# A change to a kernel

A Trainium2 kernel in raw Bass. Each change is traced through the code before it is run; then its result is given, and at the end why.

## The inputs

From the reference program:

~~~python
kernel_name = 'mk_perceiver_d4_seqx_r8_5e0c7f'
~~~

The reference program's inputs, by name, type and shape:

~~~text
x: float32 [128, 32, 128]
ctx_2048: float32 [128, 257, 256]
mask_BxS2_if0: int32 [128, 257]
L0_xattn_W_in: float32 [128, 128]
L0_xattn_b_in: float32 [128]
L0_xattn_g_res: float32 [128]
L0_xattn_g_init: float32 [256]
L0_attn_Wq: float32 [128, 128]
L0_attn_Wk: float32 [128, 32]
L0_attn_Wv: float32 [128, 32]
L0_attn_Wo: float32 [128, 128]
L0_ffn_w_q: float32 [128, 2048]
L0_ffn_bn_gamma: float32 [2048]
L0_ffn_bn_beta: float32 [2048]
L0_ffn_keys: float32 [8, 32, 2, 128]
L0_ffn_down_embed: float32 [1024, 128]
L0_ffn_up_embed: float32 [1024, 128]
L1_xattn_w_qkv: float32 [384, 128]
L1_xattn_w_proj: float32 [128, 128]
L1_xattn_b_proj: float32 [128]
L1_attn_W_in: float32 [128, 512]
L1_attn_conv_w: float32 [256, 1, 4]
L1_attn_W_x: float32 [256, 32]
L1_attn_W_dt: float32 [16, 256]
L1_attn_b_dt: float32 [256]
L1_attn_W_Bp: float32 [16, 256]
L1_attn_D_param: float32 [256]
L1_attn_W_out: float32 [256, 128]
L1_ffn_W_fc: float32 [512, 128]
L1_ffn_ln_w: float32 [512]
L1_ffn_ln_b: float32 [512]
L1_ffn_W_proj: float32 [128, 512]
L2_xattn_Wq: float32 [128, 1024]
L2_xattn_Wkv: float32 [256, 2048]
L2_xattn_null_kv: float32 [2, 64]
L2_xattn_Wout: float32 [1024, 128]
L2_xattn_ln_scale: float32 [128]
L2_xattn_ln_bias: float32 [128]
L2_attn_Wq: float32 [128, 128]
L2_attn_bq: float32 [128]
L2_attn_Wk: float32 [128, 128]
L2_attn_bk: float32 [128]
L2_attn_Wv: float32 [128, 128]
L2_attn_bv: float32 [128]
L2_attn_temperature: float32 [16, 1, 1]
L2_ffn_w1: float32 [512, 128]
L2_ffn_b1: float32 [512]
L2_ffn_w2: float32 [128, 512]
L2_ffn_b2: float32 [128]
L3_xattn_W_in: float32 [128, 128]
L3_xattn_b_in: float32 [128]
L3_xattn_g_res: float32 [128]
L3_xattn_g_init: float32 [256]
L3_attn_Wf: float32 [128, 1, 1]
L3_attn_Wi: float32 [128, 1, 1]
L3_attn_Wh: float32 [128, 1, 1]
L3_ffn_W_lin: float32 [128, 128]
L3_ffn_b_lin: float32 [128]
L3_ffn_gate_w: float32 [8, 128]
L3_ffn_left: float32 [8, 128, 4]
L3_ffn_right: float32 [8, 4, 128]
~~~

## The kernel

This version passes the check below. Parts that the changes do not touch are left out, as marked.

~~~python
from contextlib import ExitStack
import concourse.bass as bass
import numpy as np
from concourse import mybir
F32 = mybir.dt.float32
BF16 = mybir.dt.bfloat16
I32 = mybir.dt.int32
U32 = mybir.dt.uint32
ALU = mybir.AluOpType
ACT = mybir.ActivationFunctionType
X = mybir.AxisListType.X
XY = mybir.AxisListType.XY
ds = bass.ds
B, SEQ, D = 128, 32, 128
CTX, CD = 257, 256
P = 128
BT = P // SEQ
TILES = B * SEQ // P
HEADS = 16
G = 4
# ... lines 21 to 41 left out
    scale = 1.0 / np.sqrt(hd)
# ... lines 43 to 46 left out
    lag = np.where((k >= j) & (k // SEQ == j // SEQ), k - j, 0)
# ... lines 48 to 52 left out
        self.nc, self.dram, self.sems = nc, dram, []
# ... lines 54 to 60 left out
        self.psum = ctx.enter_context(nc.psum_tensor("psum", [P, 8, 512], F32))
    def c(self, name):
        return self.const[:, CONST_AT[name]:CONST_AT[name] + CONST_WIDTHS[name]]
    def sem(self, name):
        handle = self.nc.alloc_semaphore(name=name)
        self.sems.append(handle)
        return handle
# ... lines 68 to 72 left out
    def __init__(self, core, stage, name, S, bank, transposed=True, rms=False, pack=1):
        nc = core.nc
        self.core, self.nc, self.S, self.bank, self.rms, self.pack = core, nc, S, bank, rms, pack
        sb = lambda n, w: stage.enter_context(nc.sbuf_tensor(f"{name}_front_{n}_sb", [P, S, w], F32))
# ... lines 77 to 79 left out
            self.xnT = sb("xnT", P)
        self.moments, self.rstd_done, self.normed, self.turned, self.xnT_done = (
            core.sem(f"{name}_front_{n}") for n in ("moments", "rstd_done", "normed", "turned", "xnT_done"))
    def streams(self, only):
        return range(self.S) if only is None else range(only, only + 1)
    def dve_moments(self, dve, n, only=None):
        dve.drain()
        for s in self.streams(only):
            self.nc.vector.bn_stats(self.stats[:, s, :], self.core.x[:, ds(n + s, 1), :])
        dve.drain()
        for s in self.streams(only):
            self.nc.vector.bn_aggr(self.mv[:, s, :], self.stats[:, s, :]).then_inc(self.moments, 1)
    def pool_rstd(self, pool, n, only=None):
        streams = self.streams(only)
        lo, hi, count = streams[0], streams[-1] + 1, len(streams)
        var = self.mv[:, lo:hi, 1:2]
        column = lambda k: self.var[:, lo:hi, k:k + 1]
        spread_s = lambda t: t[:, :].rearrange("p (s a) -> p s a", a=1).to_broadcast([P, count, 1])
        eps, half = spread_s(self.core.eps), spread_s(self.core.half)
        pool.wait_ge(self.moments, n + hi)
        self.nc.gpsimd.tensor_tensor(column(0), var, eps, ALU.add)
        if self.rms:
            pool.drain()
            self.nc.gpsimd.tensor_tensor(column(1), column(0), eps, ALU.mult)
            pool.drain()
            self.nc.gpsimd.tensor_tensor(column(0), column(1), var, ALU.add)
        pool.drain()
        self.nc.gpsimd.tensor_tensor(self.rstd[:, lo:hi, :], column(0), half, ALU.pow).then_inc(self.rstd_done, count)
    def dve_normalise(self, dve, n, only=None):
        for s in self.streams(only):
            dve.wait_ge(self.rstd_done, n + s + 1)
            self.nc.vector.tensor_scalar(self.xn[:, s, :], self.core.x[:, ds(n + s, 1), :], self.mv[:, s, 0:1],
                                         self.rstd[:, s, :], ALU.subtract, ALU.mult).then_inc(self.normed, 1)
    def pe_transpose(self, pe, n, only=None):
        for s in self.streams(only):
            pe.wait_ge(self.normed, n + s + 1)
            self.nc.tensor.transpose(self.bank(s)[:, 0:P], self.xn[:, s, :],
                                     self.core.c("ident")).then_inc(self.turned, 1)
    def act_copy(self, act, n, only=None):
# ... lines 119 to 123 left out
def load(eng, items, sem):
    for dst, src in items:
        eng.dma_start(dst, src).then_inc(sem, 16)
    return 16 * len(items)
def add_to_x(core, t, update):
    return core.nc.vector.tensor_tensor(core.x[:, ds(t, 1), :], core.x[:, ds(t, 1), :], update, ALU.add)
def over_steps(eng, steps, step):
    with eng.Fori(0, steps - 1) as it:
        step(it, True)
    step(steps - 1, False)
# ... lines 134 to 143 left out
    nc, dram = core.nc, core.dram
    LOADS = 4
    with ExitStack() as st:
        sb = lambda n, shape, dt=F32: st.enter_context(nc.sbuf_tensor(f"start_{n}", shape, dt))
# ... lines 148 to 161 left out
        halves = sb("halves", [P, TILES])
# ... lines 163 to 259 left out
def depool_cross(core, name):
    nc, dram = core.nc, core.dram
    S, PACK = 8, 4
    with ExitStack() as st:
        sb = lambda n, shape, dt=F32: st.enter_context(nc.sbuf_tensor(f"{name}_{n}", shape, dt))
# ... lines 265 to 271 left out
        front = Front(core, st, name, S, lambda s: core.psum[:, s // PACK, s % PACK * P:s % PACK * P + P], rms=True,
                      pack=PACK)
        out = lambda u: core.psum[:, 2 + u, :].rearrange("p (s d) -> p s d", d=D)
        w_in, w_done, copied, patch_done, x_b_done, out_done, added = (core.sem(f"{name}_{n}") for n in (
            "w_in", "w_done", "copied", "patch_done", "x_b_done", "out_done", "added"))
        block = st.enter_context(nc.Block())
        U = S // PACK
# ... lines 279 to 288 left out
            def step(it, more):
                for u in range(U):
                    pool.wait_ge(out_done, it * U + u + 1)
                    nc.gpsimd.tensor_tensor(patch[:, 4 * u:4 * u + 4, :], core.ctx_n[:, ds(it * S + 4 * u, PACK), :], g4,
                                            ALU.mult).then_inc(patch_done, 1)
                for u in range(U):
                    pool.wait_ge(added, it * U + u + 1)
                    nc.gpsimd.tensor_tensor(x_b[:, 4 * u:4 * u + 4, :], core.x[:, ds(it * S + 4 * u, PACK), :], b4,
                                            ALU.add).then_inc(x_b_done, 1)
                if more:
                    front.pool_rstd(pool, (it + 1) * S)
# ... lines 300 to 312 left out
            def step(it, more):
                if more:
                    front.dve_moments(dve, (it + 1) * S)
                    dve.wait_ge(front.turned, (it + 1) * S)
                    front.dve_normalise(dve, (it + 1) * S)
                for u in range(U):
                    dve.wait_ge(out_done, (it + 1) * U + u + 1)
                    x = core.x[:, ds(it * S + 4 * u, PACK), :]
                    dve.wait_ge(x_b_done, it * U + u + 1)
                    nc.vector.tensor_tensor(x, x_b[:, 4 * u:4 * u + 4, :], out(u), ALU.add).then_inc(added, 1)
# ... lines 323 to 347 left out
    nc, dram = core.nc, core.dram
    W = 4
    with ExitStack() as st:
        sb = lambda n, shape, dt=F32: st.enter_context(nc.sbuf_tensor(f"{name}_{n}", shape, dt))
# ... lines 352 to 366 left out
        front = Front(core, st, name, W, bank_a)
# ... lines 368 to 389 left out
            def step(t, j, live):
                if live(3):
                    normalise(t - 3, (j - 3) % W)
                if live(-1):
                    front.pool_rstd(pool, t + 1 - (j + 1) % W, only=(j + 1) % W)
                if live(1):
                    mask(t - 1, (j - 1) % W)
# ... lines 397 to 400 left out
            def turn_copy(t, s):
                act.wait_ge(turned, t + 1)
                nc.scalar.copy(probT[:, s, :, :], bank_a(s).rearrange("p (b w) -> p b w", b=BT)).then_inc(probT_done, 1)
# ... lines 404 to 413 left out
            def step(t, j, live):
                if live(0):
                    front.act_copy(act, t - j, only=j)
                if live(3):
                    turn_copy(t - 3, (j - 3) % W)
                if live(0):
                    v_copy(t, j)
                if live(3):
                    mix_copy(t - 3, (j - 3) % W)
                if live(2):
                    exp(t - 2, (j - 2) % W)
# ... lines 425 to 475 left out
            def project(t, s):
                pe.wait_ge(front.xnT_done, t + 1)
                for f in range(4):
                    nc.tensor.matmul(bank_b(s)[:, f * P:(f + 1) * P], w_qk[:, f, :], front.xnT[:, s, :], start=True, stop=True)
                for b in range(BT):
                    for g in range(G):
                        last = nc.tensor.matmul(bank_a(s)[32 * g:32 * g + 32, b * 32:(b + 1) * 32],
                                                front.xnT[:, s, b * 32:(b + 1) * 32], w_v[:, g, :], start=True, stop=True)
                last.then_inc(projected, 1)
# ... lines 485 to 490 left out
            def turn(t, s):
                pe.wait_ge(normal, t + 1)
                for b in range(BT):
                    last = nc.tensor.transpose(bank_a(s)[:, b * P:(b + 1) * P],
                                               prob[:, s, b * G:(b + 1) * G, :].rearrange("p g k -> p (g k)"), core.c("ident"))
                last.then_inc(turned, 1)
# ... lines 497 to 508 left out
            def step(t, j, live):
                if live(0):
                    if live(4):
                        pe.wait_ge(added, t - 3)
                    front.pe_transpose(pe, t - j, only=j)
                if live(3):
                    turn(t - 3, (j - 3) % W)
                if live(0):
                    project(t, j)
                if live(3):
                    mix(t - 3, (j - 3) % W)
                    out(t - 3, (j - 3) % W)
                if live(1):
                    score(t - 1, (j - 1) % W)
            pe.wait_ge(w_in, 16 * (2 + G))
            pipelined(pe, W, -1, 4, step)
def product_key_experts(core, name):
    nc, dram = core.nc, core.dram
    H, K, TOP, KG = 8, 32, 8, 16
    E = K * K
    with ExitStack() as outer:
        keep = lambda n, shape, dt=F32: outer.enter_context(nc.sbuf_tensor(f"{name}_{n}", shape, dt))
# ... lines 531 to 536 left out
        S, RING = 2, 4
        sb = keep
# ... lines 539 to 545 left out
        bias = sb("bias", [P, S, H])
# ... lines 547 to 558 left out
        front = Front(core, outer, f"{name}2", S, lambda s: core.psum[:, 7, 0:P])
# ... lines 560 to 635 left out
        def _(dve):
# ... lines 637 to 641 left out
            def tops(s, groups):
                for g in groups:
                    ins = nc.vector.max(top[:, s, g, :], sims[:, s, g, :])
# ... lines 645 to 760 left out
def query_keys(core, name, w_sim, b_sim, down, up, experts_in):
    nc, dram = core.nc, core.dram
    S, KG, K = 4, 16, 32
    TOKENS = B * SEQ
    with ExitStack() as st:
        sb = lambda n, shape, dt=F32: st.enter_context(nc.sbuf_tensor(f"{name}_keys_{n}", shape, dt))
# ... lines 767 to 780 left out
        halves = sb("halves", [P, KG])
        front = Front(core, st, f"{name}1", S, None, transposed=False)
# ... lines 783 to 803 left out
        def _(dve):
# ... lines 805 to 818 left out
            for k in range(4):
                ins = nc.vector.tensor_tensor(spread_w[:, k * 512:(k + 1) * 512], w_q[:, k * 512:(k + 1) * 512],
# ... lines 821 to 871 left out
def context_attention(core, name):
    nc, dram = core.nc, core.dram
    KEYS = CTX + SEQ
    scale = 8 ** -0.5
    with ExitStack() as outer:
        keep = lambda n, shape, dt=F32: outer.enter_context(nc.sbuf_tensor(f"{name}_{n}", shape, dt))
# ... lines 878 to 883 left out
        w_in, v_sent = core.sem(f"{name}_w_in"), core.sem(f"{name}_v_sent")
# ... lines 885 to 987 left out
        def _(act):
            def exps(t, b):
                for g in range(G):
                    act.wait_ge(maxed, (t * BT + b) * G + g + 1)
                    ins = nc.scalar.activation(prob[:, b % 2, g, :], scores(g), ACT.Exp, bias=nmax[:, b % 2, g:g + 1],
                                               accum_out=total[:, b % 2, g:g + 1])
                ins.then_inc(exped, 1)
            def tile(t, before, last):
                for b in range(BT):
# ... lines 997 to 1001 left out
                    nc.scalar.copy(endT[:, b % 2, :, :], turned_end).then_inc(end_copied, 1)
            act.wait_ge(zeroed, 1)
# ... lines 1004 to 1043 left out
        def _(pe):
            def score(t, b):
                pe.wait_ge(k_in[b], (t + 1) * 16)
                pe.wait_ge(prepared, t * BT + b + 1)
                for g in range(G):
                    rows = slice(32 * g, 32 * g + 32)
                    ins = nc.tensor.matmul(scores(g), q_bd[rows, b % 2, :, :].rearrange("p j w -> p (j w)"),
                                           k_all[rows, b, :], start=True, stop=True)
                ins.then_inc(scored, 1)
            def turn(t, b):
                n = t * BT + b
                turns = lambda k: [nc.tensor.transpose(turned_bank(k)[:, g, :], prob[:, b % 2, g, k * P:(k + 1) * P],
                                                       core.c("ident")) for g in range(G)][-1]
                pe.wait_ge(copied1, n + 1)
                turns(1).then_inc(turned1, 1)
                pe.wait_ge(copied0, n + 1)
                turns(0).then_inc(turned0, 1)
                pe.wait_ge(end_copied, n + 1)
                pe.wait_ge(ended, n + 1)
                for s in range(2):
                    ins = nc.tensor.transpose(turned_end[:, s, :],
                                              end[:, b % 2, 2 * s:2 * s + 2, :].rearrange("p g k -> p (g k)"), core.c("ident"))
                ins.then_inc(turned_tail, 1)
            def project(t):
                nc.tensor.matmul(OUT, attnT[:, :], w_proj[:, :], start=True, stop=False)
                nc.tensor.matmul(OUT, core.ones[0:1, :], b_proj[:, :], start=False, stop=True).then_inc(out_done, 1)
            def mix_values(t, b, before):
# ... lines 1071 to 1086 left out
                for g in range(G):
                    ins = nc.tensor.matmul(mix(g), v_end[:, g % 2, b, g // 2, :], endT[:, b % 2, g // 2, :],
                                           start=False, stop=True)
                ins.then_inc(mixed, 1)
# ... lines 1091 to 1100 left out
            pe.sem_inc(scored, BT)
            pe.sem_inc(spread_out, 2)
            pe.sem_inc(mixed, 2)
            for done in (copied0, copied1, end_copied):
                pe.sem_inc(done, 1)
# ... lines 1106 to 1111 left out
def own_qkv(core, name, qT, kT, v, v_rows, v_sent, scale, w_in, w_proj, b_proj):
    nc, dram = core.nc, core.dram
    S, U = 8, 2
    with ExitStack() as st:
        w = st.enter_context(nc.sbuf_tensor(f"{name}_w", [D, 3 * D], F32))
        front = Front(core, st, name, S, lambda s: core.psum[:, s // 4, s % 4 * P:s % 4 * P + P], pack=4)
        made, q_done, kv_done = (core.sem(f"{name}_own_{n}") for n in ("made", "q_done", "kv_done"))
# ... lines 1119 to 1133 left out
        def _(act):
            with act.Fori(0, TILES // S) as it:
                front.act_copy(act, it * S)
                for u in range(U):
                    act.wait_ge(made, it * U + u + 1)
                    nc.scalar.activation(qT[:, ds(it * S + 4 * u, 4), :], tiles(core.psum[:, 2 + u, :]), ACT.Copy,
                                         scale=scale).then_inc(q_done, 1)
# ... lines 1141 to 1149 left out
        @block.tensor
        def _(pe):
            pe.wait_ge(w_in, 48)
            pe.sem_inc(q_done, U)
            with pe.Fori(0, TILES // S) as it:
                front.pe_transpose(pe, it * S)
                for u in range(U):
                    xnT = front.xnT[:, 4 * u:4 * u + 4, :].rearrange("p s w -> p (s w)")
                    pe.wait_ge(front.xnT_done, it * S + 4 * u + 4)
                    pe.wait_ge(q_done, it * U + u + 1)
                    nc.tensor.matmul(core.psum[:, 2 + u, :], w[:, 0:D], xnT, start=True, stop=True)
                    nc.tensor.matmul(core.psum[:, 4 + u, :], w[:, D:2 * D], xnT, start=True, stop=True)
                    for s in range(4):
                        last = nc.tensor.matmul(core.psum[:, 6 + u, s * P:(s + 1) * P], front.xnT[:, 4 * u + s, :],
                                                w[:, 2 * D:3 * D], start=True, stop=True)
# ... lines 1165 to 1343 stand in the diff
    C = H // P
    with ExitStack() as st:
        sb = lambda n, shape, dt=F32: st.enter_context(nc.sbuf_tensor(f"{name}_{n}", shape, dt))
        w_fc = sb("w_fc", [D, H])
        w_proj = sb("w_proj", [P, C, D])
        ln_w = sb("ln_w", [P, C])
        ln_b = sb("ln_b", [P, C])
        row = sb("row", [1, D])
        mass = sb("mass", [P, 2])
        limit = sb("limit", [P, 2, 2])
        low = sb("low", [P, H])
        h = sb("h", [P, S, H])
        hT = sb("hT", [P, S, C, P])
        h_stats, h_mv = sb("h_stats", [P, S, 6]), sb("h_mv", [P, S, 2])
        h_var, h_rstd = sb("h_var", [P, S, 1]), sb("h_rstd", [P, S, 1])
        bank_a = lambda s: core.psum[:, 2 * s, :]
        bank_b = lambda s: core.psum[:, 2 * s + 1, :]
        front = Front(core, st, name, S, bank_a)
        (w_in, masses, summed, w_done, row_made, row_done, wide, gelued, h_moments, h_rstd_done, h_normed, turned,
         hT_done, out_done, added) = (core.sem(f"{name}_{n}") for n in (
# ... lines 1364 to 1371 left out
        def _(pool):
            def step(it, more):
                n = it * S
                for s in range(S):
                    pool.wait_ge(h_moments, n + s + 1)
                    nc.gpsimd.tensor_tensor(h_var[:, s, :], h_mv[:, s, 1:2], core.eps[:, :], ALU.add)
                pool.drain()
                for s in range(S):
                    nc.gpsimd.tensor_tensor(h_rstd[:, s, :], h_var[:, s, :], core.half[:, :],
                                            ALU.pow).then_inc(h_rstd_done, 1)
                if more:
                    front.pool_rstd(pool, n + S)
# ... lines 1384 to 1386 left out
        def _(act):
            act.wait_ge(row_made, 1)
            nc.scalar.copy(row[:, :], core.psum[0:1, 6, 0:D]).then_inc(row_done, 1)
            with act.Fori(0, TILES // S) as it:
# ... lines 1391 to 1395 left out
                for s in range(S):
                    act.wait_ge(turned, n + s + 1)
                    nc.scalar.copy(hT[:, s, :, :], bank_a(s).rearrange("p (c w) -> p c w", c=C)).then_inc(hT_done, 1)
        @block.vector
        def _(dve):
# ... lines 1401 to 1420 left out
            def step(it, more):
                n = it * S
                for s in range(S):
                    dve.wait_ge(gelued, n + s + 1)
                    nc.vector.bn_stats(h_stats[:, s, :], h[:, s, :])
                dve.drain()
                for s in range(S):
                    nc.vector.bn_aggr(h_mv[:, s, :], h_stats[:, s, :]).then_inc(h_moments, 1)
                for s in range(S):
                    dve.wait_ge(h_rstd_done, n + s + 1)
                    nc.vector.tensor_scalar(h[:, s, :], h[:, s, :], h_mv[:, s, 0:1], h_rstd[:, s, :], ALU.subtract,
                                            ALU.mult).then_inc(h_normed, 1)
                if more:
                    front.dve_moments(dve, n + S)
                    front.dve_normalise(dve, n + S)
                for s in range(S):
                    dve.wait_ge(out_done, n + s + 1)
                    add_to_x(core, n + s, bank_b(s)[:, 0:D]).then_inc(added, 1)
# ... lines 1439 to 1442 left out
        def _(pe):
# ... lines 1444 to 1451 left out
            pe.sem_inc(added, S)
            pe.wait_ge(row_done, 1)
            with pe.Fori(0, TILES // S) as it:
                n = it * S
                front.pe_transpose(pe, n)
                for s in range(S):
                    pe.wait_ge(added, n + s + 1)
                    pe.wait_ge(front.xnT_done, n + s + 1)
                    nc.tensor.matmul(bank_b(s), front.xnT[:, s, :], w_fc[:, :], start=True, stop=True).then_inc(wide, 1)
                for s in range(S):
# ... lines 1462 to 1465 left out
                    last.then_inc(turned, 1)
# ... lines 1467 to 1472 left out
def wide_context_attention(core, name):
    with ExitStack() as outer:
        keep = lambda n, shape, dt=F32: outer.enter_context(core.nc.sbuf_tensor(f"{name}_{n}", shape, dt))
# ... lines 1476 to 1479 left out
        xnT = keep("xnT", [D, TILES, P])
# ... lines 1481 to 1485 left out
def fold_weights(core, name, m_h, u_h, w_null, v_null, last_rows):
    nc, dram = core.nc, core.dram
    F = 64
    with ExitStack() as st:
        sb = lambda n, shape, dt=F32: st.enter_context(nc.sbuf_tensor(f"{name}_{n}", shape, dt))
# ... lines 1491 to 1494 left out
        rows = sb("rows", [B, HEADS, D])
        rows_made, rows_done, rows_out = (core.sem(f"{name}_{n}") for n in ("rows_made", "rows_done", "rows_out"))
        qk_in, vo_in, diag_done, m_made, m_out, u_made, u_out, null_made = (core.sem(f"{name}_{n}") for n in (
# ... lines 1498 to 1569 left out
def transposed_tokens(core, name, xnT, w_null, null_tok):
    nc = core.nc
    S, U = 8, 2
    with ExitStack() as st:
        front = Front(core, st, name, S, lambda s: core.psum[:, s // 4, s % 4 * P:s % 4 * P + P], transposed=False, pack=4)
# ... lines 1575 to 1606 left out
def wide_attention(core, name, st, m_h, u_h, v_null, last_rows, xnT, null_tok):
    nc, dram = core.nc, core.dram
# ... lines 1609 to 1612 left out
    sb = lambda n, shape, dt=F32: st.enter_context(nc.sbuf_tensor(f"{name}_{n}", shape, dt))
# ... lines 1614 to 1636 left out
     lastT_done, mixed, mix_out, tail_in, out_done, z_copied, z_done, z_used) = (core.sem(f"{name}_{n}") for n in (
         "ln_in", "zeroed", "q_made", "q_out", "null_first", "null_rest", "scored", "maxed", "exped",
         "scaled", "turned", "probT_done", "lastT_done", "mixed", "mix_out", "tail_in", "out_done", "z_copied",
         "z_done", "z_used"))
# ... lines 1641 to 1722 left out
    def _(act):
        def exps(t, u):
            s = u % 2
            act.wait_ge(maxed, t * UNITS + u + 1)
            for g in range(2):
                ins = nc.scalar.activation(prob[:, s, g, :], scores(s)[:, g, :], ACT.Exp,
                                           bias=nmax[:, s, g:g + 1], accum_out=total[:, s, g:g + 1])
# ... lines 1730 to 1879 left out
def folded_attention(core, name):
    nc, dram = core.nc, core.dram
    S = 4
    CH = S * BT
    with ExitStack() as st:
        sb = lambda n, shape, dt=F32: st.enter_context(nc.sbuf_tensor(f"{name}_{n}", shape, dt))
# ... lines 1886 to 1889 left out
        bias = sb("bias", [P, 3 * D])
# ... lines 1891 to 1893 left out
        rows = sb("rows", [P, 2, 3, CH, SEQ])
# ... lines 1895 to 1905 left out
        front = Front(core, st, name, S, bank_a)
# ... lines 1907 to 1935 left out
                def step(it, more):
                    if more:
                        front.dve_moments(dve, (it + 1) * S)
                        dve.wait_ge(front.turned, (it + 1) * S)
                        front.dve_normalise(dve, (it + 1) * S)
                    for s in range(S):
                        dve.wait_ge(projected, it * S + s + 1)
                        nc.vector.tensor_tensor(qkv[:, ds(it * S + s, 1), :, :].rearrange("p t f d -> p (t f d)"),
                                                bank_b(s)[:, 0:3 * D], bias[:, :], ALU.add).then_inc(qkv_done, 1)
# ... lines 1945 to 2069 left out
def quantised_ffn(core, name):
    nc, dram = core.nc, core.dram
    S, H = 4, 512
    C = H // P
    ROUND = 1.5 * 2.0 ** 23
    with ExitStack() as st:
        sb = lambda n, shape, dt=F32: st.enter_context(nc.sbuf_tensor(f"{name}_{n}", shape, dt))
# ... lines 2077 to 2093 left out
        scale = sb("scale", [P, 2])
# ... lines 2095 to 2098 left out
        front = Front(core, st, name, S, bank_a, transposed=False)
# ... lines 2100 to 2120 left out
        def _(act):
            with act.Fori(0, TILES // S) as it:
# ... lines 2123 to 2126 left out
                for s in range(S):
                    act.wait_ge(wide, n + s + 1)
                    nc.scalar.activation(h[:, ds(n + s, 1), :], bank_b(s), ACT.Gelu,
                                         scale=scale[:, 0:1]).then_inc(gelued, 1)
# ... lines 2131 to 2256 left out
def min_gru(core, name):
    nc, dram = core.nc, core.dram
    S, U = 8, 2
    N = S // U * P
    with ExitStack() as st:
        sb = lambda n, shape, dt=F32: st.enter_context(nc.sbuf_tensor(f"{name}_{n}", shape, dt))
        w = sb("w", [D, 3])
        neg = sb("neg", [D, 3])
        soft = sb("soft", [P, U, 2, N])
# ... lines 2266 to 2272 left out
        bank = lambda s: core.psum[:, s // 4, s % 4 * P:s % 4 * P + P]
        front = Front(core, st, name, S, bank, pack=4)
        unit = lambda u: front.xnT[:, u * 4:u * 4 + 4, :].rearrange("p s w -> p (s w)")
        (w_in, signed, softs, diffs, gates, states, out_done) = (core.sem(f"{name}_{n}") for n in (
            "w_in", "signed", "softs", "diffs", "gates", "states", "out_done"))
# ... lines 2278 to 2307 left out
        def _(dve):
            dve.wait_ge(w_in, 16)
            nc.vector.tensor_scalar(neg[:, :], w[:, :], -1.0, None, ALU.mult)
            def step(it, more):
# ... lines 2312 to 2356 left out
def lora_experts(core, name):
    nc, dram = core.nc, core.dram
    S, E, R = 4, 8, 4
    with ExitStack() as st:
        sb = lambda n, shape, dt=F32: st.enter_context(nc.sbuf_tensor(f"{name}_{n}", shape, dt))
# ... lines 2362 to 2365 left out
        gate = sb("gate", [P, S, E])
# ... lines 2367 to 2375 left out
        front = Front(core, st, name, S, bank_a)
        (w_in, gated, shifted, exped, weighted, turned, narrowT_done, out_done) = (core.sem(f"{name}_{n}") for n in (
# ... lines 2378 to 2388 left out
        def _(act):
            with act.Fori(0, TILES // S) as it:
# ... lines 2391 to 2396 left out
                for s in range(S):
                    act.wait_ge(turned, n + s + 1)
                    nc.scalar.copy(narrowT[:, s, :], bank_a(s)[0:E * R, 0:P]).then_inc(narrowT_done, 1)
        @block.vector
        def _(dve):
            def step(it, more):
# ... lines 2403 to 2448 left out
        def _(pe):
            pe.wait_ge(w_in, 64)
            with pe.Fori(0, TILES // S) as it:
                n = it * S
                front.pe_transpose(pe, n)
                for s in range(S):
                    pe.wait_ge(front.xnT_done, n + s + 1)
                    nc.tensor.matmul(bank_a(s)[:, P:P + E + E * R], front.xnT[:, s, :], w_gate[:, :], start=True,
                                     stop=True).then_inc(gated, 1)
                for s in range(S):
                    pe.wait_ge(weighted, n + s + 1)
                    nc.tensor.transpose(bank_a(s)[0:E * R, 0:P],
                                        narrow[:, s, :, :].rearrange("p e r -> p (e r)"),
                                        core.c("ident")).then_inc(turned, 1)
# ... lines 2463 to 2468 left out
def finish(core):
    nc = core.nc
    stored = core.sem("stored")
# ... lines 2472 to 2478 left out
        core = Core(nc, dram, ctx)
# ... lines 2480 to 2499 left out
def layouts(v):
# ... lines 2501 to 2513 left out
    a["L0_ffn_w_q"] = v["L0_ffn_w_q"]
    a["L0_ffn_w_q_T"] = v["L0_ffn_w_q"].T.reshape(16, P, D).transpose(1, 0, 2)
    a["L0_ffn_keys"] = v["L0_ffn_keys"].transpose(3, 2, 0, 1).reshape(P, 16, 32)
    a["L0_ffn_gamma"] = v["L0_ffn_bn_gamma"].reshape(16, P).T
    a["L0_ffn_beta"] = v["L0_ffn_bn_beta"].reshape(16, P).T
    a["L0_ffn_down_T"] = v["L0_ffn_down_embed"].T
    a["L0_ffn_up"] = v["L0_ffn_up_embed"].reshape(8, P, D).transpose(1, 0, 2)
    a["ctx_T"] = v["ctx_2048"].transpose(0, 2, 1)
    qk_rows, v_by_half = np.split(v["L1_xattn_w_qkv"], [2 * D])
    a["L1_xattn_w_qkv_T"] = np.concatenate([qk_rows, v_by_half.reshape(2, 2, 32, D).transpose(1, 0, 2, 3).reshape(D, D)]).T
    a["L1_xattn_w_proj_T"] = v["L1_xattn_w_proj"].T
    a["L1_xattn_b_proj"] = v["L1_xattn_b_proj"].reshape(1, D)
    halves = lambda t: t.reshape(2, P, -1).transpose(1, 0, 2)
    a["L1_attn_W_in"] = v["L1_attn_W_in"].reshape(D, 4, P)
    a["L1_attn_W_x"] = halves(v["L1_attn_W_x"])
# ... lines 2529 to 2535 stand in the diff
    a["L1_ffn_W_proj_T"] = v["L1_ffn_W_proj"].T.reshape(4, P, D).transpose(1, 0, 2)
    a["L1_ffn_ln_w"] = v["L1_ffn_ln_w"].reshape(4, P).T
    a["L1_ffn_ln_b"] = v["L1_ffn_ln_b"].reshape(4, P).T
    F = 64
    heads = lambda w: w.reshape(-1, HEADS, F).transpose(2, 1, 0)
    a["L2_xattn_WqT"] = heads(v["L2_xattn_Wq"])
    a["L2_xattn_WkT"] = heads(v["L2_xattn_Wkv"][:, 0:HEADS * F])
    a["L2_xattn_WvT"] = heads(v["L2_xattn_Wkv"][:, HEADS * F:])
    a["L2_xattn_Wo"] = v["L2_xattn_Wout"].reshape(HEADS, F, D).transpose(1, 0, 2)
    a["L2_xattn_null_kv_T"] = v["L2_xattn_null_kv"].T
    a["L2_xattn_ln_scale"] = v["L2_xattn_ln_scale"].reshape(1, D)
    a["L2_xattn_ln_bias"] = v["L2_xattn_ln_bias"].reshape(1, D)
    a["L2_xattn_ctx_last_T"] = v["ctx_2048"][:, CTX - 1, :].T.reshape(2, P, B).transpose(1, 0, 2)
    a["L2_attn_Wqkv"] = np.concatenate([v[f"L2_attn_W{f}"] for f in "qkv"], axis=1)
# ... lines 2550 to 2567 left out
    dram = {k: nc.dram_tensor(f"{k}_dram", a.shape, mybir.dt.from_np(a.dtype), kind="ExternalInput").ap()
            for k, a in arrays.items()}
# ... lines 2570 to 2573 left out
~~~

## The check

Each version is built for the chip and then run in the instruction-level simulator with its race detector on. The run must end, and the outputs must be finite and agree with the reference within bounds. A version can fail by a data race, a semaphore race, a deadlock, NaN or inf, wrong values, a read of memory that it has not written, or a refusal by the build. The simulator fills memory that was never written with NaN and refuses most reads of bytes that still belong to an earlier tile.

## Change 1, to the kernel above

~~~diff
--- before.py
+++ after.py
@@ -1165,179 +1165,213 @@
                     last.then_inc(made, 1)
 def gated_scan(core, name):
     nc, dram = core.nc, core.dram
-    V, W, C, N = 2, 4, 2, 512
-    S = V * W
-    R = 16
+    W, C, N, R = 4, 2, 512, 16
+    STEPS = TILES // W
+    TAPS = 4
+    TOP = 1.0
     with ExitStack() as st:
         sb = lambda n, shape, dt=F32: st.enter_context(nc.sbuf_tensor(f"{name}_{n}", shape, dt))
         w_in = sb("w_in", [D, 2 * C, P])
-        w_x = sb("w_x", [P, C, 2 * R])
-        w_dt = sb("w_dt", [2 * R, C, P])
-        w_bp = sb("w_bp", [2 * R, C, P])
+        taps = sb("taps", [D, TAPS, C, P])
+        w_u = sb("w_u", [D, TAPS, C, P])
+        w_x = sb("w_x", [P, C, G, 2 * R])
+        w_low = sb("w_low", [P, P])
         w_out = sb("w_out", [P, C, D])
-        taps = sb("taps", [P, C, 4])
         b_dt = sb("b_dt", [P, C])
+        below = sb("below", [P, C])
         skip = sb("skip", [P, C])
-        conv = sb("conv", [P, V, C, N])
-        u = sb("u", [P, V, C, N])
-        z = sb("z", [P, V, C, N])
-        low = sb("low", [2 * R, V, N])
-        soft = sb("soft", [P, V, C, N])
-        dt = sb("dt", [P, V, C, N])
-        ub = sb("ub", [P, V, C, N])
-        y = sb("y", [P, V, C, N])
-        bank = lambda v, k: core.psum[:, 4 * v + k, :]
-        in_bank = (1, 2, 3, 0)
-        b_bank = (3, 0)
-        front = Front(core, st, name, S, lambda s: bank(s // W, 0)[:, s % W * P:(s % W + 1) * P], transposed=False)
-        xnT = sb("xnT", [D, V, N])
-        (wts_in, zeroed, in_done, conv_first, conv_done, u_done, low_made, low_done, dt_made, b_made, soft_done, y_done,
-         out_done) = (core.sem(f"{name}_{n}") for n in (
-             "wts_in", "zeroed", "in_done", "conv_first", "conv_done", "u_done", "low_made", "low_done", "dt_made",
-             "b_made", "soft_done", "y_done", "out_done"))
-        z_made, z_out, dt_read, added = (core.sem(f"{name}_{n}") for n in ("z_made", "z_out", "dt_read", "added"))
+        u = sb("u", [P, 3, C, N])
+        z = sb("z", [P, 3, C, N])
+        low = sb("low", [P, 2, N])
+        soft = sb("soft", [P, 2, C, N])
+        ub = sb("ub", [P, C, N])
+        y = sb("y", [P, 2, C, N])
+        xnT = sb("xnT", [D, 2, N])
+        x_bank, low_bank = core.psum[:, 0, :], core.psum[:, 1, :]
+        u_bank, z_bank, dt_bank = (lambda c, k=k: core.psum[:, k + c, :] for k in (2, 4, 6))
+        front = Front(core, st, name, W, lambda s: x_bank[:, s * P:(s + 1) * P], transposed=False)
+        (cleared, wts_in, scaled, u_made, u_done, z_made, z_done, low_made, low_done, dt_made, b_made, soft_in, soft_done,
+         ub_done, y_done, out_done, added) = (core.sem(f"{name}_{n}") for n in (
+             "cleared", "wts_in", "scaled", "u_made", "u_done", "z_made", "z_done", "low_made", "low_done", "dt_made",
+             "b_made", "soft_in", "soft_done", "ub_done", "y_done", "out_done", "added"))
         block = st.enter_context(nc.Block())
         seqs = lambda t: t.rearrange("p (b t) -> p b t", t=SEQ)
-        STEPS = TILES // S
+        within = lambda t: 0 <= t < STEPS
         @block.sync
         def _(sp):
-            sp.wait_ge(zeroed, 1)
-            load(sp, [(w_in[:, :, :], dram[f"{name}_W_in"]), (w_x[:, :, :], dram[f"{name}_W_x"]),
-                      (w_dt[0:R, :, :], dram[f"{name}_W_dt"]), (w_bp[R:2 * R, :, :], dram[f"{name}_W_Bp"]),
-                      (w_out[:, :, :], dram[f"{name}_W_out"]), (taps[:, :, :], dram[f"{name}_conv_w"]),
+            load(sp, [(w_in[:, :, :], dram[f"{name}_W_in"]),
+                      (taps[:, :, :, :].rearrange("p a c w -> p (a c w)"), dram[f"{name}_taps"].to_broadcast([D, TAPS * C * P])),
+                      (w_out[:, :, :], dram[f"{name}_W_out"]),
                       (b_dt[:, :], dram[f"{name}_b_dt"]), (skip[:, :], dram[f"{name}_D_param"])], wts_in)
+            load(sp, [(w_x[:, :, g, :], dram[f"{name}_W_x"]) for g in range(G)], wts_in)
+            sp.wait_ge(cleared, 1)
+            for c in range(C):
+                load(sp, [(w_low[32 * c:32 * c + R, :], dram[f"{name}_W_dt"][:, c, :]),
+                          (w_low[64 + 32 * c + R:96 + 32 * c, :], dram[f"{name}_W_Bp"][:, c, :])], wts_in)
+        WEIGHTS = 16 * (5 + G + 2 * C)
         @block.gpsimd
         def _(pool):
-            nc.gpsimd.memset(w_dt[:, :, :], 0.0)
-            nc.gpsimd.memset(w_bp[:, :, :], 0.0).then_inc(zeroed, 1)
-            with pool.Fori(0, STEPS) as it:
-                front.pool_rstd(pool, it * S)
+            nc.gpsimd.memset(w_low[:, :], 0.0).then_inc(cleared, 1)
+            front.pool_rstd(pool, 0)
+            pool.wait_ge(wts_in, WEIGHTS)
+            for a in range(TAPS):
+                nc.gpsimd.tensor_tensor(w_u[:, a, :, :], w_in[:, 0:C, :], taps[:, a, :, :], ALU.mult)
+            nc.gpsimd.tensor_scalar(below[:, :], b_dt[:, :], -1.0, TOP, ALU.mult, ALU.add).then_inc(scaled, 1)
+            for t in range(1, STEPS):
+                front.pool_rstd(pool, t * W)
         @block.scalar
         def _(act):
-            act.wait_ge(wts_in, 128)
-            with act.Fori(0, STEPS) as it:
-                for v in range(V):
-                    act.wait_ge(front.turned, it * S + (v + 1) * W)
-                    nc.scalar.copy(xnT[:, v, :], bank(v, 0)).then_inc(front.xnT_done, 1)
-                n = it * V * C
-                for v in range(V):
-                    for c in range(C):
-                        act.wait_ge(in_done, n + v * C + c + 1)
-                        nc.scalar.activation(conv[:, v, c, :], bank(v, 1 + c), ACT.Copy,
-                                             scale=taps[:, c, 3:4]).then_inc(conv_first, 1)
-                for v in range(V):
-                    act.wait_ge(z_made, it * V + v + 1)
-                    for c in range(C):
-                        ins = nc.scalar.activation(z[:, v, c, :], bank(v, in_bank[C + c]), ACT.Silu)
-                    ins.then_inc(z_out, 1)
-                for v in range(V):
-                    for c in range(C):
-                        act.wait_ge(conv_done, n + v * C + c + 1)
-                        nc.scalar.activation(u[:, v, c, :], conv[:, v, c, :], ACT.Silu).then_inc(u_done, 1)
-                for v in range(V):
-                    act.wait_ge(low_made, it * V + v + 1)
-                    nc.scalar.copy(low[:, v, :], bank(v, 0)[0:2 * R, :]).then_inc(low_done, 1)
-                for v in range(V):
-                    for c in range(C):
-                        act.wait_ge(dt_read, n + v * C + c + 1)
-                        nc.scalar.activation(soft[:, v, c, :], bank(v, 1 + c), ACT.Abs, bias=b_dt[:, c:c + 1])
+            def turn_copy(t):
+                act.wait_ge(front.turned, (t + 1) * W)
+                nc.scalar.copy(xnT[:, t % 2, :], x_bank).then_inc(front.xnT_done, 1)
+            def low_copy(t):
+                act.wait_ge(low_made, t + 1)
+                nc.scalar.copy(low[:, t % 2, :], low_bank).then_inc(low_done, 1)
+            def shortfall(t):
+                if t >= 2:
+                    act.wait_ge(y_done, t - 1)
+                for c in range(C):
+                    act.wait_ge(dt_made, t * C + c + 1)
+                    nc.scalar.activation(soft[:, t % 2, c, :], dt_bank(c), ACT.Relu, scale=-1.0,
+                                         bias=below[:, c:c + 1]).then_inc(soft_in, 1)
+            def softplus(t):
+                both = soft[:, t % 2, :, :]
                 act.drain()
-                for v in range(V):
-                    nc.scalar.activation(soft[:, v, :, :], soft[:, v, :, :], ACT.Exp, scale=-1.0)
+                nc.scalar.activation(both, both, ACT.Exp, scale=-1.0, bias=TOP)
                 act.drain()
-                for v in range(V):
-                    nc.scalar.activation(soft[:, v, :, :], soft[:, v, :, :], ACT.Ln, bias=1.0).then_inc(soft_done, 1)
+                nc.scalar.activation(both, both, ACT.Ln, bias=1.0).then_inc(soft_done, 1)
+            def gates(t):
+                if t >= 3:
+                    act.wait_ge(y_done, t - 2)
+                for c in range(C):
+                    act.wait_ge(u_made, t * C + c + 1)
+                    nc.scalar.activation(u[:, t % 3, c, :], u_bank(c), ACT.Silu).then_inc(u_done, 1)
+                for c in range(C):
+                    act.wait_ge(z_made, t * C + c + 1)
+                    nc.scalar.activation(z[:, t % 3, c, :], z_bank(c), ACT.Silu).then_inc(z_done, 1)
+            act.wait_ge(scaled, 1)
+            for t in range(-1, STEPS + 2):
+                if within(t - 2):
+                    shortfall(t - 2)
+                if within(t - 1):
+                    low_copy(t - 1)
+                if within(t + 1):
+                    turn_copy(t + 1)
+                if within(t - 2):
+                    softplus(t - 2)
+                if within(t):
+                    gates(t)
         @block.vector
         def _(dve):
-            dve.wait_ge(wts_in, 128)
-            def step(it, more):
-                n = it * V * C
-                for v in range(V):
-                    for tap in range(3):
-                        lag = 3 - tap
-                        for c in range(C):
-                            if tap == 0:
-                                dve.wait_ge(conv_first, n + v * C + c + 1)
-                            nc.vector.scalar_tensor_tensor(
-                                seqs(conv[:, v, c, :])[:, :, lag:], seqs(bank(v, 1 + c))[:, :, 0:SEQ - lag],
-                                taps[:, c, tap:tap + 1], seqs(conv[:, v, c, :])[:, :, lag:], ALU.mult, ALU.add)
-                        dve.drain()
-                    dve.sem_inc(conv_done, C)
-                for v in range(V):
-                    for c in range(C):
-                        dve.wait_ge(dt_made, n + v * C + c + 1)
-                        nc.vector.tensor_scalar(dt[:, v, c, :], bank(v, 1 + c), b_dt[:, c:c + 1], 0.0,
-                                                ALU.add, ALU.max).then_inc(dt_read, 1)
-                    for c in range(C):
-                        dve.wait_ge(b_made, n + v * C + c + 1)
-                        nc.vector.tensor_tensor(ub[:, v, c, :], u[:, v, c, :], bank(v, b_bank[c]), ALU.mult)
-                    dve.drain()
-                if more:
-                    front.dve_moments(dve, (it + 1) * S)
-                    front.dve_normalise(dve, (it + 1) * S)
-                for v in range(V):
-                    dve.wait_ge(soft_done, it * V + v + 1)
-                    nc.vector.tensor_tensor(dt[:, v, :, :], dt[:, v, :, :], soft[:, v, :, :], ALU.add)
-                    dve.drain()
-                    nc.vector.tensor_scalar(dt[:, v, :, :], dt[:, v, :, :], 1e-4, 1.0, ALU.max, ALU.min)
-                    dve.drain()
-                    nc.vector.tensor_scalar(dt[:, v, :, :], dt[:, v, :, :], -1.0, 1.0, ALU.mult, ALU.add)
-                    dve.drain()
-                    nc.vector.memset(dt[:, v, :, :].rearrange("p c (b t) -> p (c b) t", t=SEQ)[:, :, 0:1], 0.0)
-                    dve.drain()
-                    for c in range(C):
-                        nc.vector.tensor_tensor_scan(y[:, v, c, :], dt[:, v, c, :], ub[:, v, c, :], 0.0, ALU.mult, ALU.add)
-                    dve.drain()
-                    for c in range(C):
-                        nc.vector.scalar_tensor_tensor(y[:, v, c, :], u[:, v, c, :], skip[:, c:c + 1], y[:, v, c, :],
-                                                       ALU.mult, ALU.add)
-                    dve.drain()
-                    nc.vector.tensor_tensor(y[:, v, :, :], y[:, v, :, :], z[:, v, :, :], ALU.mult).then_inc(y_done, 1)
-                for v in range(V):
-                    dve.wait_ge(out_done, it * V + v + 1)
-                    x = core.x[:, ds(it * S + v * W, W), :]
-                    nc.vector.tensor_tensor(x, x, bank(v, 3).rearrange("p (t w) -> p t w", w=D),
-                                            ALU.add).then_inc(added, 1)
+            def driven(t):
+                for c in range(C):
+                    dve.wait_ge(b_made, t * C + c + 1)
+                    ins = nc.vector.tensor_tensor(ub[:, c, :], u[:, t % 3, c, :], u_bank(c), ALU.mult)
+                    ins.then_inc(ub_done, 1)
+            def scan(t):
+                a, out = soft[:, t % 2, :, :], y[:, t % 2, :, :]
+                dve.wait_ge(soft_done, t + 1)
+                nc.vector.tensor_scalar(a, a, 1e-4, 1.0, ALU.max, ALU.min)
+                dve.drain()
+                nc.vector.tensor_scalar(a, a, -1.0, 1.0, ALU.mult, ALU.add)
+                dve.drain()
+                nc.vector.memset(a.rearrange("p c (b t) -> p (c b) t", t=SEQ)[:, :, 0:1], 0.0)
+                dve.drain()
+                for c in range(C):
+                    nc.vector.tensor_tensor_scan(out[:, c, :], a[:, c, :], ub[:, c, :], 0.0, ALU.mult, ALU.add)
+                dve.drain()
+                for c in range(C):
+                    nc.vector.scalar_tensor_tensor(out[:, c, :], u[:, t % 3, c, :], skip[:, c:c + 1], out[:, c, :],
+                                                   ALU.mult, ALU.add)
+                dve.drain()
+                dve.wait_ge(z_done, (t + 1) * C)
+                nc.vector.tensor_tensor(out, out, z[:, t % 3, :, :], ALU.mult).then_inc(y_done, 1)
+            def add(t):
+                dve.wait_ge(out_done, t + 1)
+                x = core.x[:, t * W:(t + 1) * W, :]
+                nc.vector.tensor_tensor(x, x, x_bank.rearrange("p (t w) -> p t w", w=D), ALU.add).then_inc(added, 1)
             front.dve_moments(dve, 0)
             front.dve_normalise(dve, 0)
-            over_steps(dve, STEPS, step)
+            dve.wait_ge(wts_in, WEIGHTS)
+            for t in range(-1, STEPS + 4):
+                if within(t - 4):
+                    add(t - 4)
+                if within(t - 2):
+                    driven(t - 2)
+                if within(t + 2):
+                    front.dve_moments(dve, (t + 2) * W)
+                    dve.wait_ge(front.turned, (t + 2) * W)
+                    front.dve_normalise(dve, (t + 2) * W)
+                if within(t - 2):
+                    scan(t - 2)
         @block.tensor
         def _(pe):
-            pe.wait_ge(wts_in, 128)
-            pe.sem_inc(added, V)
-            with pe.Fori(0, STEPS) as it:
-                n = it * V * C
-                front.pe_transpose(pe, it * S)
-                for v in range(V):
-                    pe.wait_ge(added, it * V + v + 1)
-                    pe.wait_ge(front.xnT_done, it * V + v + 1)
-                    for m in range(2 * C):
-                        ins = nc.tensor.matmul(bank(v, in_bank[m]), w_in[:, m, :], xnT[:, v, :], start=True, stop=True)
-                        if m < C:
-                            ins.then_inc(in_done, 1)
-                    ins.then_inc(z_made, 1)
-                for v in range(V):
-                    pe.wait_ge(z_out, it * V + v + 1)
-                    pe.wait_ge(u_done, n + v * C + C)
+            def reduce(t):
+                pe.wait_ge(u_done, (t + 1) * C)
+                for c in range(C):
+                    last = nc.tensor.matmul(low_bank, w_x[:, c, :, :].rearrange("p g r -> p (g r)"), u[:, t % 3, c, :],
+                                            start=(c == 0), stop=(c == C - 1))
+                last.then_inc(low_made, 1)
+            def turn(t):
+                if t >= 1:
+                    pe.wait_ge(front.xnT_done, t)
+                if t >= 5:
+                    pe.wait_ge(added, t - 4)
+                front.pe_transpose(pe, t * W)
+            def convolve(t):
+                pe.wait_ge(front.xnT_done, t + 1)
+                if t >= 2:
+                    pe.wait_ge(ub_done, (t - 1) * C)
+                for c in range(C):
+                    for lag in range(TAPS):
+                        last = nc.tensor.matmul(seqs(u_bank(c))[:, :, lag:], w_u[:, TAPS - 1 - lag, c, :],
+                                                seqs(xnT[:, t % 2, :])[:, :, 0:SEQ - lag], start=(lag == 0),
+                                                stop=(lag == TAPS - 1))
+                    last.then_inc(u_made, 1)
+            def gate(t):
+                for c in range(C):
+                    nc.tensor.matmul(z_bank(c), w_in[:, C + c, :], xnT[:, t % 2, :], start=True, stop=True).then_inc(z_made, 1)
+            def widen(t):
+                pe.wait_ge(low_done, t + 1)
+                if t >= 1:
+                    pe.wait_ge(soft_in, t * C)
+                    pe.wait_ge(ub_done, t * C)
+                if t + 1 < STEPS:
+                    pe.wait_ge(u_done, (t + 2) * C)
+                for c in range(C):
+                    rows = slice(32 * c, 32 * c + 32)
+                    nc.tensor.matmul(dt_bank(c), w_low[rows, :], low[rows, t % 2, :], start=True, stop=True).then_inc(dt_made, 1)
+                for c in range(C):
+                    rows = slice(64 + 32 * c, 96 + 32 * c)
+                    nc.tensor.matmul(u_bank(c), w_low[rows, :], low[rows, t % 2, :], start=True, stop=True).then_inc(b_made, 1)
+            def project(t):
+                pe.wait_ge(y_done, t + 1)
+                if t >= 1:
+                    pe.wait_ge(added, t)
+                for k in range(W):
                     for c in range(C):
-                        last = nc.tensor.matmul(bank(v, 0)[0:2 * R, :], w_x[:, c, :], u[:, v, c, :], start=(c == 0),
-                                                stop=(c == C - 1))
-                    last.then_inc(low_made, 1)
-                for v in range(V):
-                    pe.wait_ge(low_done, it * V + v + 1)
-                    for c in range(C):
-                        nc.tensor.matmul(bank(v, 1 + c), w_dt[:, c, :], low[:, v, :], start=True,
-                                         stop=True).then_inc(dt_made, 1)
-                    for c in range(C):
-                        nc.tensor.matmul(bank(v, b_bank[c]), w_bp[:, c, :], low[:, v, :], start=True,
-                                         stop=True).then_inc(b_made, 1)
-                for v in range(V):
-                    pe.wait_ge(y_done, it * V + v + 1)
-                    for t in range(W):
-                        for c in range(C):
-                            last = nc.tensor.matmul(bank(v, 3)[:, t * P:(t + 1) * P], y[:, v, c, t * P:(t + 1) * P],
-                                                    w_out[:, c, :], start=(c == 0), stop=(c == C - 1))
-                    last.then_inc(out_done, 1)
+                        last = nc.tensor.matmul(x_bank[:, k * P:(k + 1) * P], y[:, t % 2, c, k * P:(k + 1) * P],
+                                                w_out[:, c, :], start=(c == 0), stop=(c == C - 1))
+                last.then_inc(out_done, 1)
+            pe.wait_ge(wts_in, WEIGHTS)
+            pe.wait_ge(scaled, 1)
+            for t in range(-1, STEPS + 3):
+                if within(t - 1):
+                    reduce(t - 1)
+                if within(t + 1):
+                    turn(t + 1)
+                if within(t):
+                    convolve(t)
+                if within(t - 3):
+                    if t + 1 < STEPS:
+                        pe.wait_ge(front.xnT_done, t + 2)
+                    project(t - 3)
+                if within(t):
+                    if t >= 1:
+                        pe.wait_ge(z_done, t * C)
+                    gate(t)
+                if within(t - 1):
+                    widen(t - 1)
 def ternary_ffn(core, name):
     nc, dram = core.nc, core.dram
     S, H = 4, 512
@@ -2529,7 +2563,7 @@
     a["L1_attn_W_dt"] = v["L1_attn_W_dt"].reshape(16, 2, P)
     a["L1_attn_W_Bp"] = v["L1_attn_W_Bp"].reshape(16, 2, P)
     a["L1_attn_W_out"] = halves(v["L1_attn_W_out"])
-    a["L1_attn_conv_w"] = halves(v["L1_attn_conv_w"].reshape(2 * P, 4))
+    a["L1_attn_taps"] = v["L1_attn_conv_w"].reshape(2 * P, 4).T.reshape(1, 4 * 2 * P)
     a["L1_attn_b_dt"] = v["L1_attn_b_dt"].reshape(2, P).T
     a["L1_attn_D_param"] = v["L1_attn_D_param"].reshape(2, P).T
     a["L1_ffn_W_fc_T"] = v["L1_ffn_W_fc"].T
~~~

### Trace

1. Hunks in order.
   - `gated_scan` constants: `V, S` go. Now `W, C, N, R = 4, 2, 512, 16`, and `STEPS = TILES // W` = 32 // 4 = 8.
   - Buffers: `w_u`, `w_low`, `below` and broadcast `taps` are new. `u` and `z` have three slots; `soft`, `y`, `low` and `xnT` have two; `ub` has one.
   - Banks: x is 0, low is 1, u and b share 2-3, z is 4-5, dt is 6-7.
   - Semaphores: 17 names replace 17 names.
   - sync: 13 loads. Pool: memset, tap products, `below`. scalar, vector and tensor streams are rewritten as unrolled pipelines.
   - `layouts`: `L1_attn_taps` of shape [1, 1024] replaces `L1_attn_conv_w`.

2. Loads. The first call has 5 items, the second G = 4, and the loop 2 x 2 = 4, giving 13. `WEIGHTS = 16 * (5 + G + 2 * C)` = 208. Every wait on `wts_in` asks for all 208, so no partial count can satisfy one. The `w_low` memset precedes its four DMAs through `sp.wait_ge(cleared, 1)`. Rows 0-15 and 32-47 hold W_dt; rows 80-95 and 112-127 hold W_Bp; the rest are zero. Nothing in `w_low` is unwritten.

3. Taps layout: `.reshape(2 * P, 4).T.reshape(1, 1024)` puts (a, c, p) at a*256 + c*128 + p, which matches `taps[:, a, c, :]`. `w_in[:, 0:C, :]` is [D, 2, P], the same shape. Only the last Pool instruction increments `scaled`; does that cover the four products? The Trainium skill's GPSIMD reference has each core take N+1 after its share of N, with completion requiring all eight cores. Completion of the `below` instruction therefore implies completion of the products. PE and ACT both wait on `scaled`.

4. Convolution values. Old: `taps[..3]` at lag 0, and tap 0 at lag 3. New: `w_u[:, TAPS - 1 - lag, c, :]`, output `[:, :, lag:]`, input `0:SEQ - lag`, the same mapping. Lag 0 covers all 512 columns with start, so later lags add where bits are set. The two channels use different banks.

5. Softplus. The Relu gives r = max(0, 1 - x - b), since `below` = 1 - b. Exp of 1 - r is exp(min(x+b, 1)), and Ln with bias 1 gives softplus(min(x+b, 1)). At the cap this is 1.313, which `ALU.min` 1.0 brings to 1, as for all larger inputs. The clamped values are identical. `bias=1.0` was already used by Ln.

6. Low projection. `w_x` is replicated G = 4 times, so bank 1 holds four copies of the 32 rows. `widen` uses rows 0, 32, 64, 96. Could different row tiles hit one bank? The PSUM page forbids that without synchronisation. The destinations are banks 6, 7, 2, 3, all distinct. Full-array users of 2-3 come next only after `ub_done`.

7. Banks 2-3, iteration t on PE: `convolve(t)`, later `widen(t-1)`.
   - t=1: `reduce(0)` waited `u_done` 2, so u(0) is out of PSUM before `convolve(1)`. `widen(0)` waits `u_done` 4, after ACT read u(1).
   - t=2: `convolve(2)` waits `ub_done` 2, which `driven(0)` gives after reading b(0).
   - t=5: `convolve(5)` waits 8, from `driven(3)`.
   - t=8: `widen(7)` skips its `u_done` wait, but `reduce(7)` has waited for 16.
   The `ins.then_inc(ub_done, 1)` line stands inside the c loop, giving two per step, consistent with these numbers.

8. Bank 0. `turn(t)` waits `xnT_done` t (previous copy) and, from t=5, `added` t-4. At iteration 4, `turn(5)` waits `added` 1, i.e. `add(0)` of `project(0)` issued at iteration 3. `project(0)` at iteration 3 waits `xnT_done` 5, so tile group 4 has been copied. `project(t)` waits `added` t. At iteration 7, no turn was issued, and group 7 had its wait of 8 at iteration 6. Each k group in `project` finishes both c matmuls before the next start flag, so clearing the bank's bits loses no open sum.

9. Other banks. Bank 1: `reduce(t)` follows `widen(t-1)`, which waited `low_done` t. Banks 4-5: `gate(t)` waits `z_done` 2t. Banks 6-7: `widen(t)` waits `soft_in` 2t, both Relu reads of t-1.

10. SBUF slots.
   - xnT: `turn_copy(t+1)` waits only `turned`; could it overwrite a slot `gate(t-1)` reads? `turn(t+1)` is after `gate(t-1)` on PE, and matmuls complete in program order by the TensorE page. That closes it. The same reasoning covers `low` by `low_made`.
   - u, z: `gates(3)` waits `y_done` 1, the end of `scan(0)`; `reduce(0)` precedes that through `low_done`.
   - soft: `shortfall(2)` waits `y_done` 1.
   - y: `scan(2)` at DVE iteration 4 follows `add(0)`, which waited `out_done` 1 from `project(0)`.
   - ub: `driven(t)` comes after `scan(t-1)`, whose drains follow its ub reads. At iterations 6 to 9, with no moments call, `scan` drains three times before reading `ub`.
   - `driven` reads u after `b_made`, which follows `reduce` and its `u_done` wait.

11. Front state. `normalise(t+2)` waits `turned` (t+2)*4, so `xn` is free. `dve_moments` drains first, and the preceding normalise waited `rstd_done`, after Pool read `mv`. Pool calls run 0, then 1..7, against DVE groups 0 and 1..7 (iterations -1 to 5). Moments read x groups ahead of those `add` changes.

12. Deadlock. At iteration -1, PE turns group 0, ACT copies it, DVE waits `turned` 4 and normalises group 1. `scaled` needs `pool_rstd(0)`, which needs DVE's moments before its own weight wait. A middle trip, t=4:
   - `reduce(3)` needs u from ACT 3; `turn(5)` needs `add(0)`, first on DVE 4.
   - `convolve(4)` needs `driven(2)` on DVE 4, whose b came from PE 3.
   - `project(1)` needs ACT's copy of 5, behind `shortfall(2)` (PE 3, `y_done` 1) and `low_copy(3)` (already reduced); its y comes from DVE 3.
   - `widen(3)` needs `gates(4)` u, behind `softplus(2)` and `y_done` 2 from DVE 3.
   All point backward. Ends: ACT reaches 9 (`softplus(7)`), DVE 11 (`add(7)`), PE 10 (`project(7)`).

13. Operands and space. Large buffers shrink: seven of 8 KiB become u 12, z 12, soft 8, y 8, ub 4. The additions are taps 4, w_u 4 and under 2 KiB more. Matmul outputs stay in one bank, and each vector instruction has at most one PSUM input. Pool touches no PSUM. The lambda generator binds `k=k` per element, so the banks do not collapse to one. Same-engine in-place chains on DVE and ACT are separated by drains.

14. Weighing. No fault survives. The riskiest access is b written by `widen(t-1)` into banks 2-3, between the reading of u(t) and `convolve(t+1)`. It is closed by `pe.wait_ge(u_done, (t + 2) * C)` and `pe.wait_ge(ub_done, (t - 1) * C)`. The forecast is that the version passes; residual risk lies in the builder's acceptance of the broadcast DRAM source and of the stepped matmul output.

Verdict before the run: it passes the check (chance of passing: 87 in 100).

### Result

The version passed the check.

## Why change 1 passed

A near version failed with a data race:

~~~text
RaceCondition: Single-core race (core 0)
READ(L1_attn_soft) without proper synchronization with prior op WRITE(L1_attn_soft) which is Activation instruction #1889, but this READ is only synchronized with Activation instructions through #1886.
Prior Instruction I-6141 : ACT Activation wait:S[L1_attn_dt_made]>=1 out=[dt.float32@L1_attn_soft_set:[[2048, 128], [1, 512]]] in=[dt.float32@psum_set+3072:[[4096, 128], [1, 512]], dt.float32@L1_attn_below_set:[[2, 128], [1, 1]], -1, 0] func=ActivationFunctionType.Relu  update:S[L1_attn_soft_in]++1
[cut]
~~~

From that version to this one:

~~~diff
--- before.py
+++ after.py
@@ -1237,4 +1237,5 @@
             def softplus(t):
                 both = soft[:, t % 2, :, :]
+                act.drain()
                 nc.scalar.activation(both, both, ACT.Exp, scale=-1.0, bias=TOP)
                 act.drain()
@@ -1335,4 +1336,5 @@
                 if t >= 1:
                     pe.wait_ge(soft_in, t * C)
+                    pe.wait_ge(ub_done, t * C)
                 if t + 1 < STEPS:
                     pe.wait_ge(u_done, (t + 2) * C)
@@ -1345,4 +1347,6 @@
             def project(t):
                 pe.wait_ge(y_done, t + 1)
+                if t >= 1:
+                    pe.wait_ge(added, t)
                 for k in range(W):
                     for c in range(C):
~~~

The easiest place to break is the ACT chain through `soft`. `shortfall` writes `soft[:, t % 2, c, :]` with Relu for each channel, and `softplus` reads both channels in place with Exp. The first `act.drain()` in `softplus` orders the two.

The near version lacks that drain. Its message names the Relu write gated by `dt_made` >= 1, so channel 0 of step 0, as ACT instruction #1889, while the reader is synchronized only through #1886. The reader's line is cut, so it is likely the first Exp. Issue order on ACT, even with copies between, did not count as completion. The rule comes from the message; the Trainium skill's VectorE page supports it with a stale ScalarE accumulator output on trn2.

Two further waits were added, and no run shows their absence alone (not run). Before `widen(7)` there is no `convolve(8)`, so `pe.wait_ge(ub_done, t * C)` asks for 14 and protects the b data of step 6 that `driven(6)` reads. Before `project(4)`, the latest `turn` asked only for `added` 3, so `pe.wait_ge(added, t)` supplies the 4 that lets `add(3)` finish reading bank 0.

The trace in hindsight. The forecast was right. Step 13 reached the deciding order, in one clause: in-place chains on DVE and ACT "are separated by drains". It did not single out the Relu-to-Exp pair, which the near run shows to be the fragile one. Step 8 quotes the `added` t wait that covers `project(4)` onward. Step 7 at its last trip names only `u_done` 16 and leaves out `ub_done` 14, which the code does hold; that is an omission. The pass settles the doubts of step 14 about the broadcast DRAM source and the stepped matmul output, as far as build and simulator go.

To carry over. When a per-channel ACT write is followed by an in-place ACT read of the whole buffer, look for a drain or semaphore between them. When a loop is unrolled into a pipeline, recheck each bank's waits in the last trips, where the stage that carried an earlier wait no longer runs.
